# Masked multi-head self-attention with output projection and residual over compacted tokens

A Trainium2 kernel in Tile, and a series of changes to it. Each change is traced through the code, then its result is given.

For each batch the kernel gathers the kept tokens by indirect DMA, transposes them on the TensorEngine, and projects them with weights split into high and low F16 parts. `run` walks the 18 steps of `S`: each step issues score matmuls and `Exp` activations for one head pair or for the tail tokens, interleaved with a cost-weighted list `m` of work, mostly for the neighbouring batches. `attend` accumulates the context in PSUM and copies it to a `"c"` tile, `recip` spreads the softmax reciprocals through DRAM, `norm` prepares `ch`, `cl` and `ct`, and `project` adds the output to the rows and scatters them. Work filed in `free` runs at the start of a named step, and the framework derives semaphores and slot waits from the order in which the tiles are accessed. If the range checks collected in `ok` fail, a general path recomputes the output.

## The inputs

The reference program's inputs, by name, type and shape:

~~~text
x: float32 [16, 512, 1024]
cond_2048: float32 [16, 1024]
L0_cond_Wq: float32 [512, 512]
L0_cond_Wo: float32 [512, 512]
~~~

## The kernel

This version passes the check below. Parts that the changes do not touch are left out, as marked.

~~~python
from contextlib import ExitStack, contextmanager
import numpy as np
import concourse.bacc as bacc
import concourse.bass as bass
import concourse.tile as tile
from concourse import mybir
from concourse.bass_utils import run_bass_kernel_spmd
from concourse.masks import make_identity
F32 = mybir.dt.float32
F32R = mybir.dt.float32r
F16 = mybir.dt.float16
I32 = mybir.dt.int32
AF = mybir.ActivationFunctionType
ALU = mybir.AluOpType
AX = mybir.AxisListType
PS = bass.MemoryType.PSUM
P = 128
D = 512
T = 1024
H = 8
DK = 64
NP = H // 2
DC = D // P
TB = T // P
SCALE = 0.125
NEG = -1.0e30
C = 544
CT = C - 512
CH = C // 2
CQ = C + 2
CM = C
HG = H // 2
CI = T - 512 - 3 * P - CT
NB = TB + 1
NMIN = 384
MMAX = 60.0
MMIN = 2.0 ** -13
SX = 256.0
SW = 4096.0
XMAX = 32768.0
WMAX = 16384.0
HPO = 300
class Fast:
    def __init__(self, ctx, tc, x, x_nat, mask_t, wq_t, wo_t, out):
# ... lines 45 to 47 left out
        pool = lambda name, bufs, **k: ctx.enter_context(tc.tile_pool(name=name, bufs=bufs, **k))
# ... lines 49 to 60 left out
    def sb(self, shape, dt, tag, bufs=1):
        return self.one.tile(shape, dt, tag=tag, bufs=bufs, name=tag)
    def pm(self, shape):
        return self.ps_m.tile(shape, F32, tag="m", name="pm")
    def setup(self, mask_t):
        nc, const = self.nc, self.const
        B = self.B
        fixed = self.fixed = lambda name, shape, dt=F32: const.tile(shape, dt, name=name)
        self.mt = fixed("mt", [P, B, TB])
        nc.sync.dma_start(out=self.mt, in_=mask_t)
        self.tri = fixed("tri", [P, P], F16)
        nc.vector.memset(self.tri, 1.0)
        nc.gpsimd.affine_select(out=self.tri, in_=self.tri, pattern=[[1, P]], compare_op=ALU.is_gt, fill=0.0,
                                base=0, channel_multiplier=-1)
        self.on16 = fixed("on16", [P, P], F16)
        nc.vector.memset(self.on16, 1.0)
        def iota(name, shape, pattern, base=0, mult=0, dt=F32):
            t = fixed(name, shape, dt)
            nc.gpsimd.iota(t, pattern=pattern, base=base, channel_multiplier=mult,
                           allow_small_or_imprecise_dtypes=True)
            return t
        self.tok = iota("tok", [P, TB], [[P, TB]], 0, 1)
        self.kk = iota("kk", [P, NB - 1], [[P, NB - 1]], P, 0)
        self.ionb = iota("ionb", [P, NB], [[1, NB]], 0, 0)
        self.io128 = iota("io128", [P, P], [[1, P]], 0, 0, F16)
        self.ident = fixed("ident", [P, P])
        make_identity(nc, self.ident)
        self.slot4 = iota("slot4", [P, 4], [[P, 4]], 0, 1)
        self.row = iota("row", [P, C - NMIN], [[1, C - NMIN]], NMIN, 0)
        self.n = fixed("n", [P, B])
        self.lo = fixed("lo", [P, B, TB], F16)
        self.oht = fixed("oht", [P, B, TB, NB], F16)
        self.hit = fixed("hit", [P, B, 4])
        self.hit_t = fixed("hit_t", [P, B])
        self.npad = fixed("npad", [P, B])
        self.ok = fixed("ok", [P, B])
    def setup2(self):
        nc, fixed = self.nc, self.fixed
        self.quad = fixed("quad", [P, HG])
        nc.vector.tensor_reduce(self.quad, self.ident.rearrange("p (r t) -> p r t", r=HG), AX.X, ALU.add)
        self.xh = fixed("xh", [P, DC, CQ], F16)
        self.xl = fixed("xl", [P, DC, CQ], F16)
        for t in (self.xh, self.xl):
            nc.gpsimd.memset(t[:, :, CM + 1:], 0.0)
        self.big = fixed("big", [P, self.B + 2])
        self.par = fixed("par", [P, 2])
        nc.vector.tensor_tensor(self.par, self.quad[:, 0:2], self.quad[:, 2:4], ALU.add)
        self.tslot = fixed("tslot", [P, 1])
        t = self.sb([P, P], F32, "v", 6)
        nc.vector.tensor_tensor(t.rearrange("p (r t) -> p r t", r=HG), self.ident.rearrange("p (r t) -> p r t", r=HG),
                                self.row[:, 512 - NMIN:].unsqueeze(1).broadcast_to([P, HG, CT]), ALU.mult)
        nc.vector.tensor_reduce(self.tslot, t, AX.X, ALU.add)
    def load(self, name, c, half=None, after=None):
        if name not in self.w:
            self.w[name] = tuple(self.fixed("w" + name + k, [P, DC, D], F16) for k in "hl")
        cols = slice(0, D) if half is None else slice(half * D // 2, (half + 1) * D // 2)
        raw = self.sb([P, D], F32, "xa", 13)[:, cols]
        self.once(self.nc.sync.dma_start(out=raw, in_=self.src[name][c * P:(c + 1) * P, cols]), after)
        self.raw[name, c, half] = raw, cols
    def split(self, name, c, half=None):
        nc = self.nc
        raw, cols = self.raw[name, c, half]
        hi, lo = (w[:, c, cols] for w in self.w[name])
        nc.scalar.activation(hi, raw, AF.Copy, scale=SW)
        nc.vector.scalar_tensor_tensor(lo, raw, SW, hi, ALU.mult, ALU.subtract)
    def slots(self, b0, b1):
        nc = self.nc
        B = b1 - b0
        NC = B * TB
# ... lines 130 to 134 left out
        nc.vector.tensor_copy(mh, mb)
        pr = self.pm([P, B, TB])
        nc.tensor.matmul(pr, lhsT=self.tri, rhs=mh, start=True, stop=False)
        for s in range(1, TB):
            nc.tensor.matmul(pr[:, :, s:], lhsT=self.on16, rhs=mh[:, :, :TB - s], start=False, stop=(s == TB - 1))
        pn = self.pm([P, B])
        for j in range(TB):
            self.pe = nc.tensor.matmul(pn, lhsT=self.on16, rhs=mh[:, :, j], start=(j == 0), stop=(j == TB - 1)).ins
        nc.vector.tensor_copy(n, pn)
        base = self.sb([P, B, TB], F32, "sc", 3)
# ... lines 145 to 166 left out
    def facts(self, b0, b1):
        nc = self.nc
        B = b1 - b0
# ... lines 170 to 212 left out
    @contextmanager
    def behind(self, *ins):
        with ExitStack() as st:
            for i in ins:
                st.enter_context(self.tc.issue_after(i))
            yield
    def once(self, dma, after):
        if after is not None:
            self.tc.add_manual_dep(dma.ins, after.name,
                                   mybir.DependencyInfo(mybir.DependencyClass.Sync, mybir.DependencyReason.DATA),
                                   reason="other transfers come first")
    def warm(self, n):
        t = self.ps_av.tile([P, P], F32, tag="av", name="warm")
        with self.behind(self.pe):
            for _ in range(n):
                self.nc.tensor.matmul(t, lhsT=self.on16, rhs=self.on16, start=True, stop=True)
    def rows(self, idx, tile):
        n = idx.shape[0]
        with self.behind(*self.pool):
            self.pool = [self.nc.gpsimd.indirect_dma_start(out=tile[:n], out_offset=None, in_=self.x,
                                                           in_offset=bass.IndirectOffsetOnAxis(ap=idx, axis=0)).ins]
        return tile
    def gather(self, b, j):
        s = self.st[b]
        if j < 4:
            s["xa"].append(self.rows(s["idx"][:, j:j + 1], self.sb([P, D], F32, "xa", 13)))
        else:
            s["xt"] = self.rows(s["idx"][:CT, 4:5], self.sb([P, D], F32, "xt"))
    def start(self, b):
        s = self.st[b] = {"xa": [], "xx": [], "v": [], "c": [], "nm": [], "corr": [], "rd": [], "xm": []}
        s["ms2"] = self.sb([P, 2 * DC], F32, "ms2", 2)
    def load_half(self, b, k, after=None):
        c, h = k // 2, k % 2
        t = self.sb([P, T // 2], F32, *((("xm", 2), ("ub", 3), ("xi", 4), ("xi", 4))[k // 2 if b < 2 else 0]))
        self.once(self.nc.sync.dma_start(out=t, in_=self.x_nat[b, c * P:(c + 1) * P, h * T // 2:(h + 1) * T // 2]), after)
        self.st[b]["xm"].append(t)
    def sum_half(self, b, k):
        s = self.st[b]
        with self.behind(*self.exp):
            self.nc.scalar.activation(s["xm"][k], s["xm"][k], AF.Copy, accum_out=s["ms2"][:, k:k + 1])
    def xsplit(self, dst, src, scaled=False):
        nc = self.nc
        with self.tc.high_priority(offset=HPO):
            if scaled:
                nc.vector.tensor_copy(self.xh[dst], src)
                self.xs = nc.vector.tensor_tensor(self.xl[dst], src, self.xh[dst], ALU.subtract).ins
            else:
                nc.scalar.activation(self.xh[dst], src, AF.Copy, scale=SX)
                self.xs = nc.vector.scalar_tensor_tensor(self.xl[dst], src, SX, self.xh[dst], ALU.mult, ALU.subtract).ins
    def range_x(self, b, c):
        nc, s = self.nc, self.st[b]
        if c == 0:
            s["top4"] = self.sb([P, DC], F32, "top4", 2)
        nc.vector.tensor_reduce(s["top4"][:, c:c + 1], self.xh[:, c, :CM + 1], AX.X, ALU.max, apply_absolute_value=True)
        if c == DC - 1:
            nc.vector.tensor_reduce(self.big[:, b:b + 1], s["top4"], AX.X, ALU.max)
    def range_w(self, name):
        wh = self.w[name][0]
        k = self.B + "qo".index(name)
        self.nc.vector.tensor_reduce(self.big[:, k:k + 1], wh, AX.XY, ALU.max, apply_absolute_value=True)
    def ranges(self):
        nc, B = self.nc, self.B
        ok = self.sb([P, B + 2], F16, "okr")
        nc.vector.tensor_scalar(ok[:, :B], self.big[:, :B], XMAX, None, ALU.is_le)
        nc.vector.tensor_scalar(ok[:, B:], self.big[:, B:], WMAX, None, ALU.is_le)
        pe = self.pm([P, B + 2])
        nc.tensor.matmul(pe, lhsT=self.on16, rhs=ok, start=True, stop=True)
        least = self.sb([P, 1], F32, "okl")
        nc.vector.tensor_reduce(least, pe, AX.X, ALU.min)
        nc.vector.tensor_scalar(least, least, float(P), None, ALU.is_equal)
        nc.vector.tensor_scalar(self.ok, self.ok, least, None, ALU.mult)
    def xt(self, b, k):
        nc, s = self.nc, self.st[b]
        n = P if k < 4 else CT
        x = s["xa"][k] if k < 4 else s["xt"]
        if b == 0:
            pt = self.ps_s.tile([P, 2, D], F32, tag="s", name="pss")[:, 0, :DC * n].rearrange("p (c n) -> p c n", c=DC)
        else:
            pt = self.pm([P, DC, n])
        for c in range(DC):
            self.pe = nc.tensor.transpose(pt[:, c, :], x[:n, c * P:(c + 1) * P], self.ident[:n, :n]).ins
        self.last_xt = self.pe
        self.xsplit((slice(None), slice(None), slice(k * P, k * P + n)), pt)
        self.last_xs = self.xs
        if k == 4:
            ms = self.sb([P, DC], F32, "ms", 2)
            m = s["ms2"].rearrange("p (c h) -> p c h", h=2)
            with self.behind(s["at"]):
                nc.vector.tensor_tensor(ms, m[:, :, 0], m[:, :, 1], ALU.add)
            nc.vector.tensor_scalar(ms, ms, SX / T, None, ALU.mult)
            self.xsplit((slice(None), slice(None), CM), ms, True)
    def query(self, b, e, g):
        nc, s = self.nc, self.st[b]
        if e == 0 and g == 0:
            s["q"] = self.sb([P, DC, CQ], F32, "q")
        cols = slice(0, CH) if g == 0 else slice(CH, CQ)
        pq = self.pm([P, CQ - CH])[:, :cols.stop - cols.start]
        wh, wl = self.w["q"]
        k = 0
        for c in range(DC):
            for w, xx in ((wh, self.xh), (wh, self.xl), (wl, self.xh)):
                nc.tensor.matmul(pq, lhsT=w[:, c, e * P:(e + 1) * P], rhs=xx[:, c, cols],
                                 start=(k == 0), stop=(k == 3 * DC - 1))
                k += 1
        nc.scalar.activation(s["q"][:, e, cols], pq, AF.Copy, scale=1.0 / (SX * SW))
        if g:
            q = s["q"][:, e, NMIN:C]
            nc.vector.tensor_tensor(q, q, s["hr"], ALU.mult)
# ... lines 321 to 335 left out
    def squares(self, v, dst, act=False, first=False):
        nc = self.nc
        sq = self.sb([P, H, DK], F32, "tmp", 2)[:, :v.shape[1]]
        if act:
            i = nc.scalar.activation(sq, v, AF.Square).ins
            if first:
                self.exp = [i]
        else:
            nc.vector.tensor_tensor(sq, v, v, ALU.mult)
        nc.vector.tensor_reduce(dst, sq, AX.X, ALU.add)
    def value(self, b, e):
        nc, s = self.nc, self.st[b]
        if e == 0:
            s["sd"] = self.sb([P, DC, H], F32, "sd")
        pv = self.pm([P, 4, P])
        for k in range(4):
            nc.tensor.transpose(pv[:, k, :], s["q"][:, e, k * P:(k + 1) * P], self.ident)
        v = self.sb([P, 4, P], F32, "v", 6)
        nc.scalar.copy(v, pv)
        s["v"].append(v)
        self.squares(v.rearrange("p k (h d) -> p (k h) d", h=2), s["sd"][:, e, :], e < 2 if b == 0 else e == 0, b == 0)
    def value_tail(self, b, g):
        nc, s = self.nc, self.st[b]
        if g == 0:
            s["vt"] = []
            s["sdt"] = self.sb([P, H], F32, "sdt")
        q = self.sb([P, 2, HG, CT], F32, "qt")
        nc.scalar.copy(q, s["q"][:, 2 * g:2 * g + 2, 512:C].unsqueeze(2).broadcast_to([P, 2, HG, CT]))
        pv = self.pm([P, 2, P])
        for k in range(2):
            nc.tensor.transpose(pv[:, k, :], q[:, k].rearrange("p r t -> p (r t)"), self.ident)
        v = self.sb([P, HG, DK], F32, "tmp", 2)
        split = lambda t: t.rearrange("p (k h) d -> p k h d", h=2)
        nc.vector.tensor_tensor(split(v), pv.rearrange("p k (h d) -> p k h d", h=2),
                                self.par.unsqueeze(1).unsqueeze(3).broadcast_to([P, 2, 2, DK]), ALU.mult)
        self.squares(v, s["sdt"][:, HG * g:HG * g + HG], g == (b > 0), b == 0)
        t = self.sb([P, 2, HG, DK], F32R, "vt", 3)
        nc.scalar.copy(t[:, 0], v)
        nc.vector.tensor_tensor(t[:, 1], v, t[:, 0].bitcast(F32), ALU.subtract)
        s["vt"].append(t)
    def shift(self, b, g):
        self.top(b, g)
        self.bottom(b, g)
    def top(self, b, g):
        nc, s = self.nc, self.st[b]
        hs = slice(HG * g, HG * g + HG)
        sm = self.sb([P, HG], F32, "sm", 2)
        nc.vector.tensor_reduce(sm.rearrange("p (e h) -> p e h", h=2),
                                s["sd"][:, 2 * g:2 * g + 2, :].rearrange("p e (k h) -> p e h k", h=2), AX.X, ALU.max)
        nc.vector.tensor_tensor(sm, sm, s["sdt"][:, hs], ALU.max)
        pt = self.pm([HG, P])
        nc.tensor.transpose(pt, sm, self.ident)
        m = s["m"] = self.sb([HG, 1], F32, "m", 2)
        nc.vector.tensor_reduce(m, pt, AX.X, ALU.max)
    def bottom(self, b, g):
        nc, s = self.nc, self.st[b]
        m = s["m"]
        pb = self.pm([P, HG])
        s["at"] = nc.tensor.transpose(pb, m.broadcast_to([HG, P]), self.ident[:HG, :HG]).ins
        nm = self.sb([P, HG + 1], F32, "nm", 4)
        nc.vector.tensor_scalar(nm[:, :HG], pb, -SCALE, None, ALU.mult)
        t = self.sb([P, HG], F32, "nq", 2)
        nc.vector.tensor_tensor(t, nm[:, :HG], self.quad, ALU.mult)
        s["top"] = nc.vector.tensor_reduce(nm[:, HG:], t, AX.X, ALU.add).ins
        okm = self.sb([P, HG], F32, "okm")
        nc.vector.tensor_scalar(okm, nm[:, :HG], -MMAX, None, ALU.is_ge)
        nc.vector.scalar_tensor_tensor(okm, nm[:, :HG], -MMIN, okm, ALU.is_le, ALU.mult)
        ok1 = self.sb([P, 1], F32, "ok1")
        nc.vector.tensor_reduce(ok1, okm, AX.X, ALU.min)
        nc.vector.tensor_tensor(self.ok[:, b:b + 1], self.ok[:, b:b + 1], ok1, ALU.mult)
        corr = self.sb([P, HG + 1], F32, "corr", 6)
        nc.scalar.activation(corr, nm, AF.Exp)
        nc.vector.tensor_scalar(corr, corr, self.npad[:, b:b + 1], None, ALU.mult)
        s["nm"].append(nm)
        s["corr"].append(corr)
    def means(self, b):
        nc, s = self.nc, self.st[b]
        s["mq"] = self.sb([P, DC], F32, "mq", 3)
        nc.vector.tensor_scalar(s["mq"], s["q"][:, :, CM], SX, None, ALU.mult)
    def scores(self, b, p, i):
        nc, s = self.nc, self.st[b]
        if "z" not in s:
            s["z"] = self.sb([P, H, 4], F32, "z", 2)
            s["zt"] = self.sb([P, 2], F32, "zt", 2)
        if i is None:
            pt = self.ps_s.tile([P, 2, 512], F32, tag="s", name="pss")
            for a in range(2):
                for g in range(2):
                    for r in range(HG):
                        xx, k = s["xx"][2 * p + r // 2], r % 2
                        nc.tensor.matmul(pt[r * CT:(r + 1) * CT, g, :CH], lhsT=xx[:, 2 * k, 512:C],
                                         rhs=xx[:, 2 * k + a, g * CH:(g + 1) * CH], start=(a == 0), stop=(a == 1))
            t = self.sb([P, C], F32, "p", 9)
            nc.scalar.activation(t.rearrange("p (g c) -> p g c", g=2), pt[:, :, :CH], AF.Exp,
                                 bias=s["nm"][p][:, HG:], scale=SCALE, accum_out=s["zt"][:, p:p + 1])
            hi = self.sb([P, C], F32R, "c", 3)
            lo = t.bitcast(F32R)
            nc.vector.tensor_copy(hi, t)
            nc.vector.tensor_tensor(lo, t, hi.bitcast(F32), ALU.subtract)
            s["pt"] = self.sb([P, 2, C], F32R, "pt")
            half = slice(0, DK), slice(DK, P)
            for k in range(2):
                nc.sync.dma_start(out=s["pt"][half[k], k, :].bitcast(F32), in_=hi[half[k]].bitcast(F32))
                nc.sync.dma_start(out=s["pt"][half[1 - k], k, :].bitcast(F32), in_=lo[half[k]].bitcast(F32))
            return None
        xx, k = s["xx"][p // 2], p % 2
        pt = self.ps_s.tile([P, 2, 512], F32, tag="s", name="pss")
        for a in range(2):
            for g in range(2):
                nc.tensor.matmul(pt[:, g, :CH], lhsT=xx[:, 2 * k, i * P:(i + 1) * P],
                                 rhs=xx[:, 2 * k + a, g * CH:(g + 1) * CH], start=(a == 0), stop=(a == 1))
        t = self.sb([P, C], F32, "p", 9)
        self.exp = [nc.scalar.activation(t.rearrange("p (g c) -> p g c", g=2), pt[:, :, :CH], AF.Exp,
                                         bias=s["nm"][p // HG][:, p % HG:p % HG + 1], scale=SCALE,
                                         accum_out=s["z"][:, p, i:i + 1]).ins]
        return t
    def attend(self, b, p, i, ps):
        nc, s = self.nc, self.st[b]
        if i == 0:
            s["pav"] = self.ps_av.tile([P, 2, 512], F32, tag="av", name="pav")
        for g in range(2):
            for k in range(2):
                cols = slice(g * CH, (g + 1) * CH)
                if i < 4:
                    nc.tensor.matmul(s["pav"][k * DK:(k + 1) * DK, g, :CH], lhsT=s["v"][p][:, i, k * DK:(k + 1) * DK],
                                     rhs=ps[k][:, cols], start=(i == 0), stop=False)
                else:
                    nc.tensor.matmul(s["pav"][:, g, :CH], lhsT=s["vt"][p // 2][:, k, p % 2 * 2:p % 2 * 2 + 2, :],
                                     rhs=s["pt"][:, p % 2, cols], start=False, stop=(k == 1))
        if i == 4:
            c = self.sb([P, C], F32, "c", 3)
            nc.scalar.copy(c.rearrange("p (g c) -> p g c", g=2), s["pav"][:, :, :CH])
            s["c"].append(c)
    def recip(self, b, p):
        nc, s = self.nc, self.st[b]
        hs, g = slice(2 * p, 2 * p + 2), p // 2
        corr = s["corr"][g]
        r = self.sb([P, 9], F32, "r", 2)
        m = r[:, :8].rearrange("p (h k) -> p h k", k=4)
        k = 9 if p % 2 == 0 else 8
        nc.vector.tensor_tensor(m, s["z"][:, hs, :], corr[:, p % 2 * 2:p % 2 * 2 + 2].unsqueeze(2).broadcast_to([P, 2, 4]), ALU.subtract)
        if k == 9:
            nc.vector.tensor_tensor(r[:, 8:], s["zt"][:, g:g + 1], corr[:, HG:], ALU.subtract)
        nc.vector.tensor_scalar(r[:, :k], r[:, :k], 1e-35, 1.0 / SX, ALU.max, ALU.mult)
        nc.vector.reciprocal(r[:, :k], r[:, :k])
        nc.vector.tensor_tensor(m, m, self.hit[:, b, :].unsqueeze(1).broadcast_to([P, 2, 4]), ALU.mult)
        if k == 9:
            nc.vector.tensor_tensor(r[:, 8:], r[:, 8:], self.hit_t[:, b:b + 1], ALU.mult)
        pt = self.pm([9, P])
        nc.tensor.transpose(pt[:k], r[:, :k], self.ident)
        rr = self.sb([9, P], F32, "rr", 2)
        with self.tc.high_priority(offset=HPO):
            nc.vector.tensor_copy(rr[:k], pt[:k])
        rd = self.dram.tile([9, P], F32, tag="rd", name="rd")
        s["rd"].append(rd)
        nc.sync.dma_start(out=rd[:k], in_=rr[:k])
        rb = self.sb([P, C], F32, "rb", 2)
        for k in range(2):
            half = slice(k * DK, (k + 1) * DK)
            nc.sync.dma_start(out=rb[half, :512],
                              in_=rd[4 * k:4 * k + 4, :].rearrange("k t -> (k t)").unsqueeze(0).broadcast_to([DK, 512]))
            t = (2 * p + k) % HG * CT
            nc.sync.dma_start(out=rb[half, 512:], in_=s["rd"][2 * g][8:9, t:t + CT].broadcast_to([DK, CT]))
        s.setdefault("rb", {})[p] = rb
    def norm(self, b, p):
        nc, s = self.nc, self.st[b]
# ... lines 502 to 504 left out
        if p == 0:
            s["ch"] = self.sb([P, NP, 512], F16, "ch") if b < self.B - 1 else self.xh[:, :, :512]
            s["cl"] = self.sb([P, NP, 512], F16, "cl") if b < self.B - 1 else self.xl[:, :, :512]
            if k == 0:
                s["ct"] = self.sb([P, NP, P], F16, "cth"), self.sb([P, NP, P], F16, "ctl")
            else:
                s["ct"] = self.st[b - 1]["ct"]
            th, tl = s["ct"]
# ... lines 513 to 524 left out
    def product(self, ch, cl, cols, po=None, es=range(DC)):
        nc = self.nc
        if po is None:
            po = self.pm([P, D])
        wh, wl = self.w["o"]
        for e in es:
            for k, (a, w) in enumerate(((ch, wh), (ch, wl), (cl, wh))):
                nc.tensor.matmul(po[:cols.stop - cols.start], lhsT=a[:, e, cols], rhs=w[:, e, :],
                                 start=(e == 0 and k == 0), stop=(e == DC - 1 and k == 2))
        return po
    def plus(self, x, po):
        self.nc.vector.scalar_tensor_tensor(x, po, 1.0 / (SX * SW), x, ALU.mult, ALU.add)
    def project(self, b, i, *part):
        s = self.st[b]
        po = self.product(s["ch"], s["cl"], slice(i * P, (i + 1) * P), *part)
        x = s["xa"][i]
        with self.tc.high_priority(offset=HPO):
            self.plus(x, po)
        self.scatter(s["idx"][:, i:i + 1], x)
    def late(self, b, j, tag="xi", bufs=4):
        s = self.st[b]
        idx = s["tails"][:len(self.group[b]) * CT] if j == 4 else s["idx"][:P if j < 8 else CI, j:j + 1]
        s.setdefault("xi", {})[j] = self.rows(idx, self.sb([P, D], F32, tag, bufs)), idx
    def project_tail(self, b, *part):
# ... lines 549 to 559 left out
        self.scatter(idx, x[:n])
    def project_means(self, b):
        nc = self.nc
        group = self.group[b]
# ... lines 564 to 573 left out
    def spread(self, group, rows):
        nc = self.nc
        ud = self.dram.tile([len(group), D], F32, tag="ud", name="ud")
        for k, row in enumerate(rows):
            nc.sync.dma_start(out=ud[k:k + 1, :], in_=row)
        for k, o in enumerate(group):
            ub = self.st[o]["ub"] = self.sb([P, D], F32, "ub", 3)
            nc.sync.dma_start(out=ub, in_=ud[k:k + 1, :].broadcast_to([P, D]))
    def rest(self, b, j):
        x, idx = self.st[b]["xi"][j]
        n = idx.shape[0]
        self.nc.vector.tensor_tensor(x[:n], x[:n], self.st[b]["ub"][:n], ALU.add)
        self.scatter(idx, x[:n])
    def scatter(self, idx, x):
        i = self.nc.gpsimd.indirect_dma_start(out=self.out, out_offset=bass.IndirectOffsetOnAxis(ap=idx, axis=0),
                                              in_=x, in_offset=None).ins
        self.tc.declare_no_dep(i, group="scatter", reason="the slots of all batches are different rows")
        self.tc.add_to_no_dep_group("scatter", i)
        self.scatters.append(i)
        self.pool = [i]
    def last(self, b, todo):
        for f in todo:
            f()
        s = self.st[b]
        self.recip(b, 3)
        pos = []
        for i in range(2):
            t = self.ps_s.tile([P, 2, D], F32, tag="s", name="pss")
            pos += [t[:, k, :] for k in range(2)]
        pos.append(self.pm([P, D]))
        for i in range(4):
            self.product(s["ch"], s["cl"], slice(i * P, (i + 1) * P), pos[i], range(3))
        self.norm(b, 3)
        tails = slice(0, len(self.group[b]) * CT)
        self.product(*s["ct"], tails, pos[4], range(1))
        for i in range(4):
            if i == 2:
                self.product(*s["ct"], tails, pos[4], range(1, 3))
            self.project(b, i, pos[i], range(3, DC))
        self.project_tail(b, pos[4], range(3, DC))
    def run(self, flag):
        B = self.B
        L = lambda f, *a: lambda: f(*a)
        S = [(p, i) for p in range(NP) for i in range(4)]
        S.insert(2, (0, None))
        S.insert(13, (1, None))
        N = len(S)
        def xt(n):
            return [(0.45, L(self.xt, n, c)) for c in range(4)] + [(0.25, L(self.xt, n, 4))]
        def query(n, e, g):
            u = [(1.37, L(self.query, n, e, g))]
            return u + [(0, L(self.qsplit, n, e))] if g else u
        def value(n, e):
            return [(0.45, L(self.value, n, e))]
        def project(o, *i):
            return [(2.6, L(self.project, o, k)) for k in i]
# ... lines 630 to 632 left out
        for i, e in enumerate(ends):
            g = list(range(ends[i - 1] + 1 if i else 0, e + 1))
            for k, b in enumerate(g):
                self.group[b] = g
                rests.setdefault(min(e + 1 + k, B - 1), []).append(b)
            tails[e + 1] = e
        for b in range(2):
# ... lines 640 to 649 left out
        for k in range(2 * DC):
            self.sum_half(0, k)
        with self.behind(self.st[0]["at"]):
            for c in range(DC):
                self.split("q", c, 0)
            self.setup2()
        self.warm(60)
        for k in range(3):
            self.xt(0, k)
            self.warm(8)
        for c in range(DC):
            self.load("q", c, 1, self.pe)
        def index1():
            with self.behind(self.last_xs):
                self.index(1)
            for j in range(5):
                self.gather(1, j)
        def shift0():
            with self.tc.high_priority(offset=HPO):
                self.shift(0, 0)
        first = query(0, 0, 0) + xt(0)[3:] + [(0, L(self.facts, 0, 2))] + query(0, 1, 0) + query(0, 0, 1)
        first += [(0, index1)] + value(0, 0) + query(0, 1, 1)[:1]
        first += [(0, L(self.split, "q", c, 1)) for c in range(DC)]
        first += [(0, lambda k=k: self.load_half(1, k, self.last_xt)) for k in range(2 * DC)]
        first += value(0, 1) + [(0, L(self.value_tail, 0, 0))] + query(0, 2, 0) + query(0, 2, 1)[:1]
        first += [(0, L(self.sum_half, 1, k)) for k in range(3)] + [(0, shift0)]
        for _, f in first:
            f()
        with self.behind(self.st[0]["top"]):
            for _, f in query(0, 1, 1)[1:] + query(0, 2, 1)[1:]:
                f()
        begin = [(1.5, lambda: None)] + query(0, 3, 0) + value(0, 2) + query(0, 3, 1) + value(0, 3)
        begin += [(0.3, L(self.value_tail, 0, 1)), (0, L(self.means, 0))]
        begin += [(0, L(self.load, "o", c)) for c in range(DC)]
        begin += [(0, L(self.range_x, 0, c)) for c in range(DC)] + [(0, L(self.range_w, "q"))]
        groups = [(g, min(h, B)) for g, h in ((2, 4), (4, 8), (8, 12), (12, 16)) if g < B]
        todo, ready, whole = [], [], []
        for b in range(B + 1):
            o, n = b - 1, b + 1
            if b == B:
                self.last(o, todo)
                break
            free, early, late = {}, [], []
            if b >= 1:
                early = [(0.1, L(self.recip, o, 3))]
                late = [(0, L(self.norm, o, 3))]
            if n < B:
                ahead = 4
                if b in tails:
                    free[0] = [L(self.late, o, 4)]
                    late += [(2.6, L(self.project_tail, o))]
                    ahead = 3
                for x in rests.get(b, []):
                    for j in range(5, 9):
                        if j < 5 + ahead:
                            free.setdefault(0, []).append(L(self.late, x, j))
                        else:
                            late.append((0, L(self.late, x, j)))
                        late.append((0, L(self.rest, x, j)))
            P_ = (lambda *i: project(o, *i)) if b else (lambda *i: [])
            tp, bt = [(0.1, L(self.top, b, 1))], [(0.1, L(self.bottom, b, 1))]
            if n < B:
                m = xt(n)[:2] + early + xt(n)[2:] + tp + query(n, 0, 0) + query(n, 0, 1) + bt + value(n, 0)
                m += query(n, 1, 0) + late + P_(0) + query(n, 1, 1) + P_(1)
                m += [(0, L(self.range_x, n, c)) for c in range(DC)]
                r = P_(2) + value(n, 1) + [(0.25, L(self.value_tail, n, 0))] + query(n, 2, 0) + query(n, 2, 1)
                r += query(n, 3, 0) + [(0.1, L(self.top, n, 0))] + value(n, 2) + query(n, 3, 1)
                r += [(0.1, L(self.bottom, n, 0))] + P_(3) + value(n, 3)
                r += [(0.25, L(self.value_tail, n, 1)), (0, L(self.means, n))]
                if b + 2 < B:
                    m += [(0.5, L(self.index, b + 2))]
                    for j in range(5):
                        r.insert(2 * j + 1, (0, L(self.gather, b + 2, j)))
                if b == 0:
                    for c in range(DC):
                        r.insert(1 + 3 * c, (0, L(self.split, "o", c)))
                m += r
            else:
                places = [("xi", 4), ("xa", 13)]
                come = [[(0, L(self.late, x, j, *places[k % 2])) for j in range(5, 9)] for k, x in enumerate(rests[b])]
                leave = [[(0, L(self.rest, x, j)) for j in range(5, 9)] for x in rests[b]]
                free[0] = [f for _, f in come[0]]
                free[3] = [L(self.late, b, 4, "xa", 13)] + [f for _, f in come[1]]
                m = early + tp + bt + [(2.6, L(self.project_means, b))] + late + leave[0] + P_(0, 1)
                for c, l in zip(come[2:] + [[]], leave[1:]):
                    m += c + l
                m += P_(2, 3)
            for g in groups:
                if b == g[0] - 1:
                    m.insert(7, (0.1, L(self.facts, *g)))
                if b == g[0] - 2:
                    m.insert(7 if b == 0 else 0, (0.1, L(self.slots, *g)))
            if b == 1:
                m.append((0, L(self.range_w, "o")))
            if b == B - 1:
                m.append((0.1, self.ranges))
            if b == 0:
                m = begin + m
            if b + 2 < B:
                self.start(b + 2)
                for k in range(2 * DC):
                    at = 3 * k // 2 + (0 if b else 4)
                    free.setdefault(at, []).append(L(self.load_half, b + 2, k))
                    free.setdefault(at + 3, []).append(L(self.sum_half, b + 2, k))
            if b == 0:
                for k in range(3, 2 * DC):
                    free.setdefault(k // 2, []).append(L(self.sum_half, 1, k))
            total = sum(c for c, _ in m)
            done, pos = 0.0, 0
            for st, (p, i) in enumerate(S):
                for f in free.get(st, []):
                    f()
                if i is None:
                    self.scores(b, p, None)
                else:
                    ps = [self.scores(b, 2 * p, i)]
                    if i == 2 and whole:
                        whole.pop()()
                    ps.append(self.scores(b, 2 * p + 1, i))
                goal = total * (st + 1) / N
                fill = []
                while pos < len(m) and (done + m[pos][0] / 2 <= goal or st == N - 1):
                    fill.append(m[pos])
                    done += m[pos][0]
                    pos += 1
                big = st >= 4 and [c >= 1 for c, _ in fill if c > 0.1][:1] == [True]
                fill = [f for _, f in fill]
                now = []
                if i in (0, 2):
                    ready, todo = todo, []
                elif i in (1, 3):
                    now, ready = ready, []
                for f in fill + now if big else now + fill:
                    f()
                if i is not None:
                    todo.append(L(self.attend, b, p, i, ps))
                if i == 3:
                    (whole if p < 3 else todo).append(L(self.attend, b, p, 4, None))
                    if p < 3:
                        free.setdefault(st + 2, []).append(L(self.recip, b, p))
                        free.setdefault(st + 5, []).append(L(self.norm, b, p))
            self.st.pop(b - 4, None)
        bad = self.const.tile([1, 1], F32, name="bad")
        self.nc.vector.tensor_reduce(bad, self.ok[0:1, :], AX.X, ALU.add)
        self.nc.vector.tensor_scalar(flag, bad, -1.0, float(B), ALU.mult, ALU.add)
def general_batch(tc, pools, consts, b, x, mask, out):
    nc = tc.nc
    big, wrk, small, ps_s, ps_t, ps_o = pools
    ident, wq, wo = consts
    bs = bass.ds(b, 1)
    xt = big.tile([P, TB, D], F32, name="g_xt")
    nc.sync.dma_start(out=xt, in_=x[bs].rearrange("o (j p) d -> p (o j) d", p=P))
    cm = big.tile([P, T], F32, name="g_cm")
    nc.scalar.dma_start(out=cm, in_=mask[bs].broadcast_to([P, T]))
    rm = small.tile([P, TB], F32, name="g_rm")
    with nc.allow_non_contiguous_dma(reason="mask by token"):
        nc.scalar.dma_start(out=rm, in_=mask[bs].rearrange("o (j p) -> p (o j)", p=P))
    neg = big.tile([P, T], F32, name="g_neg")
    nc.vector.tensor_scalar(neg, cm, -1.0, -NEG, ALU.add, ALU.mult)
    xT = big.tile([P, DC, T], F32, name="g_xT")
    for c in range(DC):
        for g in range(2):
            pt = ps_t.tile([P, 4, P], F32, name="g_pt")
            for k in range(4):
                nc.tensor.transpose(pt[:, k, :], xt[:, 4 * g + k, c * P:(c + 1) * P], ident)
            nc.vector.tensor_copy(xT[:, c, g * 512:(g + 1) * 512], pt.rearrange("p k t -> p (k t)"))
    qT = big.tile([P, DC, T], F32, name="g_qT")
    for e in range(DC):
        for g in range(2):
            pq = ps_o.tile([P, 512], F32, name="g_po")
            for c in range(DC):
                nc.tensor.matmul(pq, lhsT=wq[:, c, e * P:(e + 1) * P], rhs=xT[:, c, g * 512:(g + 1) * 512],
                                 start=(c == 0), stop=(c == DC - 1))
            nc.scalar.copy(qT[:, e, g * 512:(g + 1) * 512], pq)
    v = big.tile([P, TB, D], F32, name="g_v")
    for j in range(TB):
        pt = ps_t.tile([P, 4, P], F32, name="g_pt")
        for e in range(DC):
            nc.tensor.transpose(pt[:, e, :], qT[:, e, j * P:(j + 1) * P], ident)
        nc.vector.tensor_copy(v[:, j, :], pt.rearrange("p k t -> p (k t)"))
    for i in range(TB):
        ctx = wrk.tile([P, D], F32, name="g_ctx")
        for h in range(H):
            r0, e = (h % 2) * DK, h // 2
            ps = ps_s.tile([P, T], F32, name="g_ps")
# ... lines 835 to 837 left out
            lg = wrk.tile([P, T], F32, name="g_lg")
# ... lines 839 to 841 left out
            mx = small.tile([P, 1], F32, name="g_mx")
            nc.vector.tensor_reduce(mx, lg, AX.X, ALU.max)
            nmx = small.tile([P, 1], F32, name="g_nmx")
            nc.vector.tensor_scalar(nmx, mx, -1.0, None, ALU.mult)
            z = small.tile([P, 1], F32, name="g_z")
            p = wrk.tile([P, T], F32, name="g_p")
            nc.scalar.activation(p, lg, AF.Exp, bias=nmx, scale=1.0, accum_out=z)
            rz = small.tile([P, 1], F32, name="g_rz")
            nc.vector.reciprocal(rz, z)
            pT = wrk.tile([P, TB, P], F32, name="g_pT")
            for g in range(2):
                pt = ps_t.tile([P, 4, P], F32, name="g_pt")
# ... lines 854 to 856 left out
            pc = ps_o.tile([P, DK], F32, name="g_pc")
# ... lines 858 to 861 left out
        cT = wrk.tile([P, 4, P], F32, name="g_cT")
        pt = ps_t.tile([P, 4, P], F32, name="g_pt")
# ... lines 864 to 866 left out
        po = ps_o.tile([P, 512], F32, name="g_po")
        for e in range(DC):
            nc.tensor.matmul(po, lhsT=cT[:, e, :], rhs=wo[:, e, :], start=(e == 0), stop=(e == DC - 1))
        ot = wrk.tile([P, D], F32, name="g_ot")
        nc.vector.tensor_tensor(ot, po, xt[:, i, :], ALU.add)
        nc.sync.dma_start(out=out[bs, i * P:(i + 1) * P, :].rearrange("o p d -> (o p) d"), in_=ot)
def general(tc, x, mask, wq_t, wo_t, out, B):
# ... lines 874 to 876 left out
    with ExitStack() as c:
        pool = lambda name, bufs, **k: c.enter_context(tc.tile_pool(name=name, bufs=bufs, **k))
# ... lines 879 to 881 left out
        ident = k.tile([P, P], F32, name="g_ident")
        make_identity(nc, ident)
        wq = k.tile([P, DC, D], F32, name="g_wq")
        nc.sync.dma_start(out=wq, in_=wq_t.rearrange("(c p) e -> p c e", p=P))
        wo = k.tile([P, DC, D], F32, name="g_wo")
# ... lines 887 to 889 left out
def attention_kernel(tc, x, x_nat, mask_t, mask, wq_t, wo_t, out):
    nc = tc.nc
    B = x.shape[0] // T
    with tc.tile_pool(name="flag", bufs=1) as fp:
        flag = fp.tile([1, 1], I32, name="flag")
# ... lines 895 to 898 left out
        with tc.If(bad > 0):
            first = nc.vector.memset(flag, 0)
            for i in fast.scatters:
                tc.add_manual_dep(first.ins, i.name, mybir.DependencyInfo(mybir.DependencyClass.Sync, mybir.DependencyReason.DATA),
                                  reason="the rows are written again")
            general(tc, x, mask, wq_t, wo_t, out, B)
def arrays_of(x, cond_2048, L0_cond_Wq, L0_cond_Wo):
    B = x.shape[0]
    return {
        "x_in": np.ascontiguousarray(np.transpose(x, (0, 2, 1))).reshape(B * T, D),
        "x_nat_in": np.ascontiguousarray(x),
        "mask_t_in": np.ascontiguousarray(np.transpose(cond_2048.reshape(B, TB, P), (2, 0, 1))),
        "mask_in": np.ascontiguousarray(cond_2048),
        "wq_in": np.ascontiguousarray(np.transpose(L0_cond_Wq)),
        "wo_in": np.ascontiguousarray(np.transpose(L0_cond_Wo)),
    }
def kernel(x, cond_2048, L0_cond_Wq, L0_cond_Wo):
    nc = bacc.Bacc("TRN2", target_bir_lowering=False, num_devices=1)
    arrays = arrays_of(x, cond_2048, L0_cond_Wq, L0_cond_Wo)
    aps = [nc.dram_tensor(n, a.shape, mybir.dt.from_np(a.dtype), kind="ExternalInput").ap() for n, a in arrays.items()]
    out = nc.dram_tensor("y_out", arrays["x_in"].shape, F32, kind="ExternalOutput").ap()
    with tile.TileContext(nc) as tc:
        attention_kernel(tc, *aps, out)
    r = run_bass_kernel_spmd(nc, [arrays], core_ids=[0])
    B, d, t = x.shape
    return np.ascontiguousarray(np.transpose(r.results[0]["y_out"].reshape(B, t, d), (0, 2, 1)))
~~~

## The check

Each version is built for the chip and then run in the instruction-level simulator with its race detector on. The run must end, and the outputs must be finite and agree with the reference within bounds. A version can fail by a data race (a PSUM bank conflict among them), a semaphore race, a deadlock, NaN or inf, wrong values, a read of memory that it has not written, or a refusal by the build. The simulator fills memory that was never written with NaN and refuses most reads of bytes that still belong to an earlier tile. Tile gives a tile its slot at its first write; tiles of one tag take their slots in the order in which the code first writes them, while other ready work may be reordered; a deadlock over slots is found when the kernel is built.

## Change 1, to the kernel above

~~~diff
--- before.py
+++ after.py
@@ -425,7 +425,7 @@
                         xx, k = s["xx"][2 * p + r // 2], r % 2
                         nc.tensor.matmul(pt[r * CT:(r + 1) * CT, g, :CH], lhsT=xx[:, 2 * k, 512:C],
                                          rhs=xx[:, 2 * k + a, g * CH:(g + 1) * CH], start=(a == 0), stop=(a == 1))
-            t = self.sb([P, C], F32, "p", 9)
+            t = self.sb([P, C], F32, "p", 14)
             nc.scalar.activation(t.rearrange("p (g c) -> p g c", g=2), pt[:, :, :CH], AF.Exp,
                                  bias=s["nm"][p][:, HG:], scale=SCALE, accum_out=s["zt"][:, p:p + 1])
             hi = self.sb([P, C], F32R, "c", 3)
@@ -444,7 +444,7 @@
             for g in range(2):
                 nc.tensor.matmul(pt[:, g, :CH], lhsT=xx[:, 2 * k, i * P:(i + 1) * P],
                                  rhs=xx[:, 2 * k + a, g * CH:(g + 1) * CH], start=(a == 0), stop=(a == 1))
-        t = self.sb([P, C], F32, "p", 9)
+        t = self.sb([P, C], F32, "p", 14)
         self.exp = [nc.scalar.activation(t.rearrange("p (g c) -> p g c", g=2), pt[:, :, :CH], AF.Exp,
                                          bias=s["nm"][p // HG][:, p % HG:p % HG + 1], scale=SCALE,
                                          accum_out=s["z"][:, p, i:i + 1]).ins]
@@ -618,6 +618,7 @@
         S.insert(2, (0, None))
         S.insert(13, (1, None))
         N = len(S)
+        share = [0.15 if i == 1 else 0.7 if i is None else 1.0 for _, i in S]
         def xt(n):
             return [(0.45, L(self.xt, n, c)) for c in range(4)] + [(0.25, L(self.xt, n, 4))]
         def query(n, e, g):
@@ -683,7 +684,7 @@
         begin += [(0, L(self.load, "o", c)) for c in range(DC)]
         begin += [(0, L(self.range_x, 0, c)) for c in range(DC)] + [(0, L(self.range_w, "q"))]
         groups = [(g, min(h, B)) for g, h in ((2, 4), (4, 8), (8, 12), (12, 16)) if g < B]
-        todo, ready, whole = [], [], []
+        todo, held = [], []
         for b in range(B + 1):
             o, n = b - 1, b + 1
             if b == B:
@@ -763,28 +764,23 @@
                     self.scores(b, p, None)
                 else:
                     ps = [self.scores(b, 2 * p, i)]
-                    if i == 2 and whole:
-                        whole.pop()()
                     ps.append(self.scores(b, 2 * p + 1, i))
-                goal = total * (st + 1) / N
+                goal = total * sum(share[:st + 1]) / sum(share)
                 fill = []
                 while pos < len(m) and (done + m[pos][0] / 2 <= goal or st == N - 1):
                     fill.append(m[pos])
                     done += m[pos][0]
                     pos += 1
-                big = st >= 4 and [c >= 1 for c, _ in fill if c > 0.1][:1] == [True]
-                fill = [f for _, f in fill]
-                now = []
-                if i in (0, 2):
-                    ready, todo = todo, []
-                elif i in (1, 3):
-                    now, ready = ready, []
-                for f in fill + now if big else now + fill:
+                for _, f in fill:
                     f()
+                if i == 1:
+                    for f in todo:
+                        f()
+                    todo = []
                 if i is not None:
-                    todo.append(L(self.attend, b, p, i, ps))
+                    held.append(L(self.attend, b, p, i, ps))
                 if i == 3:
-                    (whole if p < 3 else todo).append(L(self.attend, b, p, 4, None))
+                    todo, held = held + [L(self.attend, b, p, 4, None)], []
                     if p < 3:
                         free.setdefault(st + 2, []).append(L(self.recip, b, p))
                         free.setdefault(st + 5, []).append(L(self.norm, b, p))
~~~

The change collects a pair's `attend` calls in `held`, runs them together at step `i == 1` of the next pair, weights the fill by `share`, and raises tag `"p"` to 14 slots. Two things are to be checked: whether 14 `"p"` slots cover every tile live until the delayed `attend` calls read them and fit in SBUF, and whether each `norm` follows the `attend` that appends its `s["c"]` tile.

A step with a numeric `i` writes two `"p"` tiles, a `None` step one. Pair 0 writes eight at steps 0, 1, 3 and 4 and the tail tile, whose last readers are the DMAs into `s["pt"]`, comes at step 2; its `attend` calls run in step 6, after steps 5 and 6 added four: 8 + 4 = 12 live, or at most 13 with the tail tile. Pair 2 (steps 9 to 12, tail 13, readers in step 15) also reaches 12, at most 13 with the tail tile, and pairs 1 and 3 reach 12. Fourteen slots cover them. Five more slots cost 5 × 544 × 4 = 10,880 bytes per partition; the printed tiles then total about 170,000 of the 208 KiB that the Trainium skill's SBUF page calls usable, which leaves about 43,000 for the tiles in the lines left out.

Pairs 0, 1 and 2 get their `"c"` tile in steps 6, 10 and 15; their `norm` runs at 9, 13 and 17, all below N = 18. The single `"pt"` slot is read by the tail calls in steps 6 and 10 before step 13 writes it again, and in step 15 and the next batch's step 1 before that batch's step 2 does.

Pair 3's calls run in step 1 of the next batch. `share` sums to 14.0, so that goal is 1.15/14 of `total`, under 2.5, while 6.91 stands ahead of `late`; in the last batch it is 1.1 against 2.9. `last` runs `todo` before `norm`.

Verdict: it passes the check.

Result: the version passed the check.

## Change 2, to the kernel above

~~~diff
--- before.py
+++ after.py
@@ -102,6 +102,10 @@
         self.xl = fixed("xl", [P, DC, CQ], F16)
         for t in (self.xh, self.xl):
             nc.gpsimd.memset(t[:, :, CM + 1:], 0.0)
+        self.rcol = [fixed("rcol%d" % k, [P, P]) for k in range(2)]
+        self.smcol = [fixed("smcol%d" % k, [P, P]) for k in range(2)]
+        for t in self.rcol + self.smcol:
+            nc.gpsimd.memset(t, 0.0)
         self.big = fixed("big", [P, self.B + 2])
         self.par = fixed("par", [P, 2])
         nc.vector.tensor_tensor(self.par, self.quad[:, 0:2], self.quad[:, 2:4], ALU.add)
@@ -379,19 +383,20 @@
     def top(self, b, g):
         nc, s = self.nc, self.st[b]
         hs = slice(HG * g, HG * g + HG)
-        sm = self.sb([P, HG], F32, "sm", 2)
+        wide = self.smcol[g]
+        sm = wide[:, :HG]
         nc.vector.tensor_reduce(sm.rearrange("p (e h) -> p e h", h=2),
                                 s["sd"][:, 2 * g:2 * g + 2, :].rearrange("p e (k h) -> p e h k", h=2), AX.X, ALU.max)
         nc.vector.tensor_tensor(sm, sm, s["sdt"][:, hs], ALU.max)
-        pt = self.pm([HG, P])
-        nc.tensor.transpose(pt, sm, self.ident)
-        m = s["m"] = self.sb([HG, 1], F32, "m", 2)
+        pt = self.pm([P, P])
+        nc.tensor.transpose(pt, wide, self.ident)
+        m = s["m"] = self.sb([P, 1], F32, "m", 2)
         nc.vector.tensor_reduce(m, pt, AX.X, ALU.max)
     def bottom(self, b, g):
         nc, s = self.nc, self.st[b]
         m = s["m"]
         pb = self.pm([P, HG])
-        s["at"] = nc.tensor.transpose(pb, m.broadcast_to([HG, P]), self.ident[:HG, :HG]).ins
+        s["at"] = nc.tensor.matmul(pb, lhsT=m.broadcast_to([P, P]), rhs=self.ident[:, :HG], start=True, stop=True).ins
         nm = self.sb([P, HG + 1], F32, "nm", 4)
         nc.vector.tensor_scalar(nm[:, :HG], pb, -SCALE, None, ALU.mult)
         t = self.sb([P, HG], F32, "nq", 2)
@@ -467,10 +472,13 @@
             nc.scalar.copy(c.rearrange("p (g c) -> p g c", g=2), s["pav"][:, :, :CH])
             s["c"].append(c)
     def recip(self, b, p):
+        self.recip_sums(b, p)
+        self.recip_rows(b, p)
+    def recip_sums(self, b, p):
         nc, s = self.nc, self.st[b]
         hs, g = slice(2 * p, 2 * p + 2), p // 2
         corr = s["corr"][g]
-        r = self.sb([P, 9], F32, "r", 2)
+        r = self.rcol[p % 2][:, :9]
         m = r[:, :8].rearrange("p (h k) -> p h k", k=4)
         k = 9 if p % 2 == 0 else 8
         nc.vector.tensor_tensor(m, s["z"][:, hs, :], corr[:, p % 2 * 2:p % 2 * 2 + 2].unsqueeze(2).broadcast_to([P, 2, 4]), ALU.subtract)
@@ -481,8 +489,11 @@
         nc.vector.tensor_tensor(m, m, self.hit[:, b, :].unsqueeze(1).broadcast_to([P, 2, 4]), ALU.mult)
         if k == 9:
             nc.vector.tensor_tensor(r[:, 8:], r[:, 8:], self.hit_t[:, b:b + 1], ALU.mult)
-        pt = self.pm([9, P])
-        nc.tensor.transpose(pt[:k], r[:, :k], self.ident)
+    def recip_rows(self, b, p):
+        nc, s = self.nc, self.st[b]
+        g, k = p // 2, 9 if p % 2 == 0 else 8
+        pt = self.pm([P, P])
+        nc.tensor.transpose(pt, self.rcol[p % 2], self.ident)
         rr = self.sb([9, P], F32, "rr", 2)
         with self.tc.high_priority(offset=HPO):
             nc.vector.tensor_copy(rr[:k], pt[:k])
@@ -689,9 +700,9 @@
             if b == B:
                 self.last(o, todo)
                 break
-            free, early, late = {}, [], []
+            free, early, late = {}, ([], []), []
             if b >= 1:
-                early = [(0.1, L(self.recip, o, 3))]
+                early = [(0, L(self.recip_sums, o, 3))], [(0.1, L(self.recip_rows, o, 3))]
                 late = [(0, L(self.norm, o, 3))]
             if n < B:
                 ahead = 4
@@ -709,7 +720,7 @@
             P_ = (lambda *i: project(o, *i)) if b else (lambda *i: [])
             tp, bt = [(0.1, L(self.top, b, 1))], [(0.1, L(self.bottom, b, 1))]
             if n < B:
-                m = xt(n)[:2] + early + xt(n)[2:] + tp + query(n, 0, 0) + query(n, 0, 1) + bt + value(n, 0)
+                m = xt(n)[:1] + early[0] + xt(n)[1:3] + early[1] + xt(n)[3:] + tp + query(n, 0, 0) + query(n, 0, 1) + bt + value(n, 0)
                 m += query(n, 1, 0) + late + P_(0) + query(n, 1, 1) + P_(1)
                 m += [(0, L(self.range_x, n, c)) for c in range(DC)]
                 r = P_(2) + value(n, 1) + [(0.25, L(self.value_tail, n, 0))] + query(n, 2, 0) + query(n, 2, 1)
@@ -730,7 +741,7 @@
                 leave = [[(0, L(self.rest, x, j)) for j in range(5, 9)] for x in rests[b]]
                 free[0] = [f for _, f in come[0]]
                 free[3] = [L(self.late, b, 4, "xa", 13)] + [f for _, f in come[1]]
-                m = early + tp + bt + [(2.6, L(self.project_means, b))] + late + leave[0] + P_(0, 1)
+                m = early[0] + early[1] + tp + bt + [(2.6, L(self.project_means, b))] + late + leave[0] + P_(0, 1)
                 for c, l in zip(come[2:] + [[]], leave[1:]):
                     m += c + l
                 m += P_(2, 3)
@@ -786,7 +797,8 @@
                 if i == 3:
                     (whole if p < 3 else todo).append(L(self.attend, b, p, 4, None))
                     if p < 3:
-                        free.setdefault(st + 2, []).append(L(self.recip, b, p))
+                        free.setdefault(st + 2, []).append(L(self.recip_sums, b, p))
+                        free.setdefault(st + 3, []).append(L(self.recip_rows, b, p))
                         free.setdefault(st + 5, []).append(L(self.norm, b, p))
             self.st.pop(b - 4, None)
         bad = self.const.tile([1, 1], F32, name="bad")
~~~

The change replaces the small tiles in `top` and `recip` by zeroed full-width `smcol` and `rcol` tiles, makes `bottom` a matmul, and splits `recip` into `recip_sums` and `recip_rows`. Two things are to be checked: whether everything the full-width transposes and the matmul in `bottom` read is written and finite, and whether each `recip_rows` reads `rcol[p % 2]` before a later `recip_sums` overwrites it.

`setup2` zeroes all 128 columns of the four tiles before `first` reaches `shift0`. `top` writes columns 0 to 3 of `wide`, so its transpose has head values in rows 0 to 3 and zeros below, and `tensor_reduce` fills `m` on all 128 partitions. In `bottom`, `pb[j, h]` is the sum over k of `m[k]` times `ident[k, h]`, which is `m[h]`; every other term is a finite value times zero. `recip_sums` writes nine columns for even `p` and eight for odd; its divisors are at least 1e-35/256, so the reciprocals are finite, and only `pt[:k]` is copied on.

`rcol[0]` serves pairs 0 and 2: sums at steps 6 and 14, rows at 7 and 15. `rcol[1]` has pair 1 at 10 and 11.

Pair 3's two parts stand in that order near the front of the next batch's `m`, behind at most 1.45 of cost; the goal at step 1 already exceeds 2.9, or they lead the list. They are issued long before step 10. Each read precedes the next write in code order, and the framework makes that write wait.

Verdict: it passes the check.

Result: the version passed the check.

## Change 3, on top of change 1

~~~diff
--- before.py
+++ after.py
@@ -616,7 +616,7 @@
         L = lambda f, *a: lambda: f(*a)
         S = [(p, i) for p in range(NP) for i in range(4)]
         S.insert(2, (0, None))
-        S.insert(13, (1, None))
+        S.insert(12, (1, None))
         N = len(S)
         share = [0.15 if i == 1 else 0.7 if i is None else 1.0 for _, i in S]
         def xt(n):
~~~

The change moves the tail scores of the second head group, `(1, None)`, one step earlier in `S`, ahead of `(2, 3)`. Two things are to be checked: whether pair 1's tail `attend` is issued before `scores(b, 1, None)` replaces `s["pt"]`, and whether every `recip` and `norm` filed in `free` at `st + 2` and `st + 5` falls on a step that the loop over `S` reaches.

`S` now holds `(2, 2)` at step 11, `(1, None)` at 12, `(2, 3)` at 13 and pair 3 at 14 to 17, with N = 18. Pair 1 ends at step 8, its calls move to `todo`, and they run in step 10, where `i == 1`. `scores(b, 1, None)` replaces `s["pt"]` only at step 12, so that reader comes first and the first place holds.

`free` is created anew for each batch and is read by `free.get(st, [])` for steps 0 to 17. Pair 0 ends at 4 and files `norm` under 9; pair 1 ends at 8 and files it under 13. Pair 2 ends at 13: `recip` goes under 15, but `norm` goes under 13 + 5 = 18. No step has that number, and the dictionary is dropped, so `norm(b, 2)` is never called; `late` brings only `norm(o, 3)`.

`s["ch"]` is `[P, NP, 512]`, a plane per pair. In batch 1, `P_(0)` calls `project(0, 0)`, and `product` reads `a[:, e, cols]` for e = 0 to 3. Plane 2 was never filled, so the matmul reads unwritten bytes.

Verdict: it reads memory that it has not written, or goes out of bounds.

Result: the version read memory that it had not written, or went out of bounds.

~~~text
RuntimeError: Attempt to read data for sbuf tensor ch_1122 (id: 185) accessed memory that's uninitialized
~~~

## Change 4, on top of change 2

~~~diff
--- before.py
+++ after.py
@@ -430,7 +430,7 @@
                         xx, k = s["xx"][2 * p + r // 2], r % 2
                         nc.tensor.matmul(pt[r * CT:(r + 1) * CT, g, :CH], lhsT=xx[:, 2 * k, 512:C],
                                          rhs=xx[:, 2 * k + a, g * CH:(g + 1) * CH], start=(a == 0), stop=(a == 1))
-            t = self.sb([P, C], F32, "p", 9)
+            t = self.sb([P, C], F32, "p", 14)
             nc.scalar.activation(t.rearrange("p (g c) -> p g c", g=2), pt[:, :, :CH], AF.Exp,
                                  bias=s["nm"][p][:, HG:], scale=SCALE, accum_out=s["zt"][:, p:p + 1])
             hi = self.sb([P, C], F32R, "c", 3)
@@ -449,7 +449,7 @@
             for g in range(2):
                 nc.tensor.matmul(pt[:, g, :CH], lhsT=xx[:, 2 * k, i * P:(i + 1) * P],
                                  rhs=xx[:, 2 * k + a, g * CH:(g + 1) * CH], start=(a == 0), stop=(a == 1))
-        t = self.sb([P, C], F32, "p", 9)
+        t = self.sb([P, C], F32, "p", 14)
         self.exp = [nc.scalar.activation(t.rearrange("p (g c) -> p g c", g=2), pt[:, :, :CH], AF.Exp,
                                          bias=s["nm"][p // HG][:, p % HG:p % HG + 1], scale=SCALE,
                                          accum_out=s["z"][:, p, i:i + 1]).ins]
@@ -629,6 +629,7 @@
         S.insert(2, (0, None))
         S.insert(13, (1, None))
         N = len(S)
+        share = [0.15 if i == 1 else 0.7 if i is None else 1.0 for _, i in S]
         def xt(n):
             return [(0.45, L(self.xt, n, c)) for c in range(4)] + [(0.25, L(self.xt, n, 4))]
         def query(n, e, g):
@@ -694,7 +695,7 @@
         begin += [(0, L(self.load, "o", c)) for c in range(DC)]
         begin += [(0, L(self.range_x, 0, c)) for c in range(DC)] + [(0, L(self.range_w, "q"))]
         groups = [(g, min(h, B)) for g, h in ((2, 4), (4, 8), (8, 12), (12, 16)) if g < B]
-        todo, ready, whole = [], [], []
+        todo, held = [], []
         for b in range(B + 1):
             o, n = b - 1, b + 1
             if b == B:
@@ -774,28 +775,23 @@
                     self.scores(b, p, None)
                 else:
                     ps = [self.scores(b, 2 * p, i)]
-                    if i == 2 and whole:
-                        whole.pop()()
                     ps.append(self.scores(b, 2 * p + 1, i))
-                goal = total * (st + 1) / N
+                goal = total * sum(share[:st + 1]) / sum(share)
                 fill = []
                 while pos < len(m) and (done + m[pos][0] / 2 <= goal or st == N - 1):
                     fill.append(m[pos])
                     done += m[pos][0]
                     pos += 1
-                big = st >= 4 and [c >= 1 for c, _ in fill if c > 0.1][:1] == [True]
-                fill = [f for _, f in fill]
-                now = []
-                if i in (0, 2):
-                    ready, todo = todo, []
-                elif i in (1, 3):
-                    now, ready = ready, []
-                for f in fill + now if big else now + fill:
+                for _, f in fill:
                     f()
+                if i == 1:
+                    for f in todo:
+                        f()
+                    todo = []
                 if i is not None:
-                    todo.append(L(self.attend, b, p, i, ps))
+                    held.append(L(self.attend, b, p, i, ps))
                 if i == 3:
-                    (whole if p < 3 else todo).append(L(self.attend, b, p, 4, None))
+                    todo, held = held + [L(self.attend, b, p, 4, None)], []
                     if p < 3:
                         free.setdefault(st + 2, []).append(L(self.recip_sums, b, p))
                         free.setdefault(st + 3, []).append(L(self.recip_rows, b, p))
~~~

The change runs each pair's `attend` calls together during the next pair, weights the fill by `share`, and gives tag `"p"` 14 slots, keeping the split `recip`. Two things are to be checked: whether 14 `"p"` slots hold all live score tiles and fit in SBUF beside `rcol` and `smcol`, and whether, for each pair, `recip_rows` follows `recip_sums` and `norm` follows both `recip_rows` and the tail `attend`.

Each numeric step writes two `"p"` tiles and a `None` step one. Pair 0 (steps 0, 1, 3, 4), the tail tile of step 2 and the four tiles of steps 5 and 6 make at most 13 live before pair 0's `attend` calls run in step 6. Pair 2 with the tail at 13 and steps 14 and 15 makes at most 13 too; the others make 12. Fourteen slots suffice. Five extra slots take 10,880 bytes per partition, beside 4 × 512 = 2,048 for `rcol` and `smcol`; the printed tiles total about 172,000 of the roughly 208 KiB usable, which leaves about 41,000 for the tiles in the lines left out.

Pairs 0, 1 and 2 run `recip_sums` at 6, 10, 14, `recip_rows` at 7, 11, 15, the tail `attend` in 6, 10, 15, and `norm` at 9, 13, 17, the last step. So `rb` and the `"c"` tile both exist first.

For pair 3, `early[1]` needs 1.40 to 1.50 of progress, while step 1's goal, 1.15/14 of at least 26.21 and under 30, is between 2.15 and 2.5; in the last batch it leads the list. `attend` runs in that step. `norm` waits behind 6.91, or 2.9 in the last batch against a goal of 1.1, so it follows.

Verdict: it passes the check.

Result: the version passed the check.
